# A change to a kernel

A Trainium2 kernel in Tile. Each change is traced through the code before it is run; then its result is given, and at the end why.

## The inputs

The reference program's inputs, by name, type and shape:

~~~text
x: float32 [64, 32, 256]
ctx_768: float32 [64, 257, 192]
mask_BxS2_bf1: bool [64, 257]
L0_xattn_Wq: float32 [256, 256]
L0_xattn_Wk: float32 [192, 256]
L0_xattn_Wv: float32 [192, 256]
L0_xattn_Wo: float32 [256, 256]
L0_attn_Wq: float32 [256, 256]
L0_attn_bq: float32 [256]
L0_attn_Wk: float32 [256, 256]
L0_attn_bk: float32 [256]
L0_attn_Wv: float32 [256, 256]
L0_attn_bv: float32 [256]
L0_ffn_Wr: float32 [256, 8]
L0_ffn_br: float32 [8]
L0_ffn_W1: float32 [8, 256, 1024]
L0_ffn_b1: float32 [8, 1024]
L0_ffn_W2: float32 [8, 1024, 512]
L0_ffn_b2: float32 [8, 512]
L0_ffn_W3: float32 [8, 512, 256]
L0_ffn_b3: float32 [8, 256]
~~~

## The kernel

This version passes the check below.

~~~python
from contextlib import ExitStack
import concourse.bass as bass
import concourse.tile as tile
from concourse import mybir
from concourse._compat import with_exitstack
F32 = mybir.dt.float32
I32 = mybir.dt.int32
U8 = mybir.dt.uint8
AF = mybir.ActivationFunctionType
ALU = mybir.AluOpType
AX = mybir.AxisListType
PSUM = bass.MemoryType.PSUM
DRAM = bass.MemoryType.DRAM
ET = mybir.EngineType
P = 128
FMAX = 3.4028234663852886e38
EPS = 1e-5
B, S, D = 64, 32, 256
M, CD = 257, 192
HEADS, HD = 16, 16
E, F1, F2 = 8, 1024, 512
T = B * S
NT = T // P
KL = M - 1
BG = 4
MAXT = NT + E - 1
NWA = 2 * F1 + (F1 + F2) // P
_COLS = {}
_n = 0
for _name, _w in (
    ("ident", 128),
    ("ones", 128),
    ("before", 128),
    ("band", 128),
    ("qhead", 2),
    ("own", 2),
    ("rank", E),
    ("step", NT - 1),
    ("tile", NT - 1),
    ("after", NT - 1),
    ("queue", E),
    ("row", P),
    ("column", E * NT),
    ("token", NT),
    ("here", 1),
):
    _COLS[_name] = (_n, _n + _w)
    _n += _w
NCONST = _n
PACK1 = (("clast", 3 * B), ("wk", 3 * P), ("wv", 3 * D))
PACK2 = (("wq", 2 * D), ("consts", NCONST))
PACK3 = (
    ("wo", 2 * D), ("lq", 2 * D), ("lk", 2 * D), ("lv", 2 * D), ("wr", 2 * E),
    ("bv", D), ("br", E), ("bq", 2), ("bk", 2),
)
def constants():
    import numpy as np
    c = np.zeros((P, NCONST), np.float32)
    p = np.arange(P)
    def put(name, value):
        a, b = _COLS[name]
        c[:, a:b] = value
    put("ident", p[:, None] == p[None, :])
    put("ones", 1.0)
    put("before", p[:, None] < p[None, :])
    near = (p[:, None] // S == p[None, :] // S) & (abs(p[:, None] - p[None, :]) <= 2)
    put("band", np.where(near, 0.0, FMAX))
    own = (p[:, None] // HD) % 2 == np.arange(2)[None, :]
    put("qhead", np.where(own, HD**-0.5, 0.0))
    put("own", np.where(own, -1.0, 0.0))
    put("rank", E - np.arange(E)[None, :])
    put("step", P * np.arange(1, NT)[None, :])
    put("tile", np.arange(NT - 1)[None, :])
    put("after", np.arange(1, NT)[None, :])
    put("queue", T * np.arange(E)[None, :])
    put("row", p[None, :])
    put("column", P * np.arange(E * NT)[None, :])
    put("token", P * np.arange(NT)[None, :] + p[:, None] - T)
    put("here", p[:, None])
    return c
@with_exitstack
def perceiver_layer_kernel(
    ctx: ExitStack,
    tc: tile.TileContext,
    x: bass.AP,
    ctxt: bass.AP,
    mask: bass.AP,
    pack1: bass.AP,
    pack2: bass.AP,
    pack3: bass.AP,
    WA: bass.AP,
    WB: bass.AP,
    WC: bass.AP,
    b3: bass.AP,
    out: bass.AP,
):
    nc = tc.nc
    cpool = ctx.enter_context(tc.tile_pool(name="const", bufs=1))
    keep = ctx.enter_context(tc.tile_pool(name="keep", bufs=1))
    dram = ctx.enter_context(tc.tile_pool(name="dram", bufs=1, space=DRAM))
    def packed(name, src, cols):
        t = cpool.tile([P, src.shape[1]], F32, name=name)
        views, at = {}, 0
        for key, n in cols:
            views[key] = t[:, at : at + n]
            at += n
        return t, views
    p1, v1 = packed("pack1", pack1, PACK1)
    p2, v2 = packed("pack2", pack2, PACK2)
    p3, v3 = packed("pack3", pack3, PACK3)
    k_ = {name: v2["consts"][:, a:b] for name, (a, b) in _COLS.items()}
    ident = k_["ident"]
    clast = v1["clast"].rearrange("p (r b) -> p r b", b=B)
    wk = v1["wk"].rearrange("p (r n) -> p r n", n=P)
    wv = v1["wv"].rearrange("p (r n) -> p r n", n=D)
    wq = v2["wq"].rearrange("p (c n) -> p c n", n=D)
    wo, lq, lk, lv, wr = (
        v3[name].rearrange("p (c n) -> p c n", c=2) for name in ("wo", "lq", "lk", "lv", "wr")
    )
    bv_row, br_row, bq_col, bk_col = (v3[name] for name in ("bv", "br", "bq", "bk"))
    eps_col = cpool.tile([P, 1], F32)
    nc.vector.memset(eps_col, EPS)
    xs = keep.tile([P, NT, D], F32)
    x_v = x.rearrange("(t p) d -> p t d", p=P)
    zero = cpool.tile([P, 2 * D // P], F32)
    nc.vector.memset(zero, 0.0)
    NQ = T // P
    table_x = dram.tile([T + 1, 2, D], F32, name="table_x")
    hot = cpool.tile([P, NT, E], F32, name="hot")
    before = cpool.tile([P, NT + 1, E], F32, name="before")
    nc.vector.memset(before[:, 0, :], 0.0)
    table = cpool.tile([P, E * NQ], F32, name="table")
    nc.vector.memset(table, float(T))
    psp = ctx.enter_context(tc.tile_pool(name="ps", bufs=8, space=PSUM))
    stat = ctx.enter_context(tc.tile_pool(name="stat", bufs=3))
    ctx.enter_context(
        tc.manual_schedule(engines={ET.PE, ET.DVE, ET.Activation, ET.Pool})
    )
    def bank(name, shape=(512,)):
        n = 1
        for w in shape:
            n *= w
        t = psp.tile([P, 512], F32, name=name, tag="bank")[:, 0:n]
        return t if len(shape) == 1 else t.rearrange("p (a b) -> p a b", b=shape[1])
    class Norm:
        def __init__(self):
            self.mv = stat.tile([P, 6, 2], F32, name="mv")
            self.rstd, self.var, self.half, self.nxt, self.shift = (
                stat.tile([P, 6], F32, name=part)
                for part in ("rstd", "var", "half", "nxt", "shift")
            )
        def moments(self, col, src):
            st = stat.tile([P, nc.vector.BN_STATS_DIM], F32, name="st")
            nc.vector.bn_stats(st, src)
            nc.vector.bn_aggr(self.mv[:, col, :], st)
        def root(self, c):
            nc.scalar.activation(self.nxt[:, c], self.mv[:, c, 1], AF.Sqrt, bias=eps_col)
            nc.vector.reciprocal(self.rstd[:, c], self.nxt[:, c])
            nc.vector.scalar_tensor_tensor(
                self.shift[:, c], self.mv[:, c, 0], -1.0, self.rstd[:, c], ALU.mult, ALU.mult
            )
        def newton(self, c):
            nc.vector.tensor_scalar(self.var[:, c], self.mv[:, c, 1], EPS, None, ALU.add)
            nc.vector.tensor_scalar(
                self.nxt[:, c].bitcast(I32), self.var[:, c].bitcast(I32), 1, None,
                ALU.logical_shift_right,
            )
            nc.vector.tensor_scalar(
                self.rstd[:, c].bitcast(I32), self.nxt[:, c].bitcast(I32), -1.0,
                float(0x5F3759DF), ALU.mult, ALU.add,
            )
            nc.vector.tensor_scalar(self.shift[:, c], self.mv[:, c, 0], -1.0, None, ALU.mult)
            y, w = self.rstd[:, c], self.nxt[:, c]
            nc.gpsimd.tensor_scalar(self.half[:, c], self.var[:, c], -0.5, None, ALU.mult)
            for _ in range(3):
                nc.gpsimd.tensor_tensor(w, y, y, ALU.mult)
                nc.gpsimd.tensor_tensor(w, w, self.half[:, c], ALU.mult)
                nc.gpsimd.tensor_scalar(w, w, 1.5, None, ALU.add)
                nc.gpsimd.tensor_tensor(y, y, w, ALU.mult)
            nc.gpsimd.tensor_tensor(self.shift[:, c], self.shift[:, c], y, ALU.mult)
        def apply(self, dst, src, col):
            nc.scalar.activation(
                dst, src, AF.Identity, bias=self.shift[:, col : col + 1],
                scale=self.rstd[:, col : col + 1],
            )
        def apply_v(self, dst, src, col):
            nc.vector.tensor_scalar(
                dst, src, self.rstd[:, col : col + 1], self.shift[:, col : col + 1],
                ALU.mult, ALU.add,
            )
    lw = ctx.enter_context(tc.tile_pool(name="lw", bufs=2))
    sp = ctx.enter_context(tc.tile_pool(name="sp", bufs=3))
    xnT, proj, soft, xw, rT, logits, onehots = {}, {}, {}, {}, {}, {}, {}
    def turned(srcs, split=False):
        dst = lw.tile([P, 2, 256], F32, name="xnT", bufs=3)
        ps = bank("xt", (2, 256))
        for c in range(2):
            for i, src in enumerate(srcs):
                nc.tensor.transpose(
                    ps[:, c, i * P : (i + 1) * P], src[:, c * P : (c + 1) * P], ident
                )
        if split:
            nc.vector.tensor_copy(dst[:, 0, :], ps[:, 0, :])
            nc.scalar.copy(dst[:, 1, :], ps[:, 1, :])
        else:
            nc.scalar.copy(dst, ps)
        return dst
    def tiles_of(u):
        return slice(2 * u, 2 * u + 2)
    def normed_in(u, norm, col, both=False):
        xn = lw.tile([P, 2, D], F32, name="xn")
        for i in range(2):
            (norm.apply_v if both and i else norm.apply)(
                xn[:, i, :], xs[:, 2 * u + i, :], col + i
            )
        return xn
    def turn_in(u, xn, split=False):
        xnT[u] = turned([xn[:, i, :] for i in range(2)], split)
        nc.gpsimd.tensor_tensor(
            xs[:, tiles_of(u), :], xs[:, tiles_of(u), :],
            bv_row.unsqueeze(1).to_broadcast([P, 2, D]), ALU.add,
        )
    def project_qk(u):
        xt = xnT[u]
        qT = lw.tile([P, 2, 256], F32, name="qT")
        kt = lw.tile([P, 2, 256], F32, name="akT")
        for c in range(2):
            ps = bank("am", (2, 256))
            for h, w in enumerate((lq, lk)):
                for k in range(2):
                    nc.tensor.matmul(
                        ps[:, h, :], w[:, k, c * P : (c + 1) * P], xt[:, k, :],
                        start=k == 0, stop=k == 1,
                    )
            nc.vector.tensor_scalar(
                qT[:, c, :], ps[:, 0, :], bq_col[:, c : c + 1], -(D**-0.5), ALU.add, ALU.mult
            )
            nc.scalar.activation(kt[:, c, :], ps[:, 1, :], AF.Identity, bias=bk_col[:, c : c + 1])
        proj[u] = [qT, kt]
    def project_v(u):
        xt = xnT.pop(u)
        v = lw.tile([P, 2, D], F32, name="av")
        ps = bank("av", (2, D))
        for i in range(2):
            for k in range(2):
                nc.tensor.matmul(
                    ps[:, i, :], xt[:, k, i * P : (i + 1) * P], lv[:, k, :],
                    start=k == 0, stop=k == 1,
                )
        nc.scalar.copy(v, ps)
        proj[u].append(v)
    def attend_1(u):
        qT, kt, _ = proj[u]
        ps = bank("as", (2, P))
        nmx = sp.tile([P, 2], F32, name="anmx")
        sums = sp.tile([P, 2], F32, name="asums")
        p = lw.tile([P, 2, P], F32, name="ap")
        for i in range(2):
            cols = slice(i * P, (i + 1) * P)
            for k in range(2):
                nc.tensor.matmul(
                    ps[:, i, :], qT[:, k, cols], kt[:, k, cols], start=k == 0, stop=k == 1
                )
        for i in range(2):
            nc.vector.tensor_tensor_reduce(
                out=p[:, i, :], in0=ps[:, i, :], in1=k_["band"], scale=1.0, scalar=FMAX,
                op0=ALU.add, op1=ALU.min, accum_out=nmx[:, i : i + 1],
            )
            nc.scalar.activation(
                p[:, i, :], p[:, i, :], AF.Exp, bias=nmx[:, i : i + 1], scale=-1.0,
                accum_out=sums[:, i : i + 1],
            )
        soft[u] = (p, sums)
    def attend_2(u, norm, col):
        p, sums = soft.pop(u)
        _, _, v = proj.pop(u)
        rd = sp.tile([P, 2], F32, name="ard")
        nc.vector.reciprocal(rd, sums)
        ps = bank("at", (2, P))
        for i in range(2):
            nc.tensor.transpose(ps[:, i, :], p[:, i, :], ident)
        pt = lw.tile([P, 2, P], F32, name="apt", bufs=1)
        nc.scalar.copy(pt, ps)
        w = lw.tile([P, 2, 2, D], F32, name="aw")
        o = bank("ao", (2, D))
        for i in range(2):
            nc.tensor.matmul(o[:, i, :], pt[:, i, :], v[:, i, :], start=True, stop=True)
        for i in range(2):
            nc.vector.scalar_tensor_tensor(
                w[:, i, 1, :], o[:, i, :], rd[:, i : i + 1], xs[:, 2 * u + i, :],
                ALU.mult, ALU.add,
            )
            norm.moments(col + i, w[:, i, 1, :])
        xw[u] = w
    def normed_out(u, norm, col, both=False):
        w = xw[u]
        for i in range(2):
            (norm.apply_v if both and i else norm.apply)(w[:, i, 0, :], w[:, i, 1, :], col + i)
        nc.sync.dma_start(
            out=table_x[2 * u * P : 2 * (u + 1) * P, :, :].rearrange("(t p) a d -> p t (a d)", p=P),
            in_=w.rearrange("p t a d -> p t (a d)"),
        )
    def turn_out(u, split=False):
        w = xw.pop(u)
        rT[u] = turned([w[:, i, 0, :] for i in range(2)], split)
    def route_1(u, ps, at):
        xt = rT.pop(u)
        for i in range(2):
            for c in range(2):
                nc.tensor.matmul(
                    ps[:, at + i, :], xt[:, c, i * P : (i + 1) * P], wr[:, c, :],
                    start=c == 0, stop=c == 1,
                )
    def route_2(t0, n, ps):
        def over_experts(v):
            return v.unsqueeze(2).to_broadcast([P, n, E])
        def over_tiles(v):
            return v.unsqueeze(1).to_broadcast([P, n, E])
        lg = sp.tile([P, 4, E], F32, name="lg")[:, 0:n, :]
        top = sp.tile([P, 4], F32, name="top")[:, 0:n]
        h = hot[:, t0 : t0 + n, :]
        nc.vector.tensor_tensor(lg, ps, over_tiles(br_row), ALU.add)
        nc.vector.tensor_reduce(top, lg, AX.X, ALU.max)
        nc.vector.tensor_tensor(lg, lg, over_experts(top), ALU.is_equal)
        nc.vector.tensor_tensor(lg, lg, over_tiles(k_["rank"]), ALU.mult)
        nc.vector.tensor_reduce(top, lg, AX.X, ALU.max)
        nc.vector.tensor_tensor(h, over_tiles(k_["rank"]), over_experts(top), ALU.is_equal)
        for t in range(t0, t0 + n):
            nc.gpsimd.tensor_tensor(before[:, t + 1, :], before[:, t, :], hot[:, t, :], ALU.add)
    def route_3(t0, n, last=False):
        tiles = slice(t0, t0 + n)
        ps = bank("pre", (n, E))
        flat = ps.rearrange("p t e -> p (t e)")
        nc.tensor.matmul(
            flat, k_["before"], hot[:, tiles, :].rearrange("p t e -> p (t e)"),
            start=True, stop=False,
        )
        nc.tensor.matmul(
            flat, k_["ones"], before[:, tiles, :].rearrange("p t e -> p (t e)"),
            start=False, stop=True,
        )
        at = sp.tile([P, 4, E], F32, name="at")[:, 0:n, :]
        slot = sp.tile([P, 4], F32, name="slot")[:, 0:n]
        row = sp.tile([P, 4], F32, name="row")[:, 0:n]
        n_i = sp.tile([P, 4], I32, name="n_i")[:, 0:n]
        nc.vector.tensor_tensor(
            at, ps, k_["queue"].unsqueeze(1).to_broadcast([P, n, E]), ALU.add
        )
        nc.vector.tensor_tensor(at, at, hot[:, tiles, :], ALU.mult)
        nc.vector.tensor_reduce(slot, at, AX.X, ALU.add)
        nc.vector.tensor_copy(n_i, slot)
        nc.vector.tensor_scalar(n_i, n_i, P - 1, None, ALU.bitwise_and)
        nc.vector.tensor_copy(row, n_i)
        nc.vector.tensor_tensor(slot, slot, row, ALU.subtract)
        for i in range(n):
            is_row = lw.tile([P, P], F32, name="is_row", bufs=4)
            is_col = lw.tile([P, E * NQ], F32, name="is_col", bufs=4)
            cols = nc.vector if last else nc.gpsimd
            nc.gpsimd.tensor_scalar(is_row, k_["row"], row[:, i : i + 1], None, ALU.is_equal)
            cols.tensor_scalar(
                is_col, k_["column"], slot[:, i : i + 1], k_["token"][:, t0 + i : t0 + i + 1],
                ALU.is_equal, ALU.mult,
            )
            onehots[t0 + i] = (is_row, is_col)
    def route_4(t0, n):
        ps = bank("table_ps", (P,))
        for i in range(n):
            is_row, is_col = onehots.pop(t0 + i)
            nc.tensor.matmul(ps, is_row, is_col, start=i == 0, stop=i == n - 1)
        return ps
    def enter_table(ps):
        nc.vector.tensor_tensor(table, table, ps, ALU.add)
    NP = B // 2
    with tc.tile_pool(name="xq", bufs=1) as qpool, tc.tile_pool(
        name="xin", bufs=2
    ) as inp, tc.tile_pool(name="xkv", bufs=3) as kvp, tc.tile_pool(
        name="xp", bufs=2
    ) as pp, tc.tile_pool(name="xw", bufs=2) as wp:
        qd = {}
        vlast = qpool.tile([P, NP, 2, 2], F32, name="vlast")
        def queries_in(u, norm, col, both=False):
            xn = normed_in(u, norm, col, both)
            xnT["q", u] = turned([xn[:, i, :] for i in range(2)], both)
        def queries(u):
            xt = xnT.pop(("q", u))
            qd[u] = [qpool.tile([P, 8, 2, S], F32, name=f"qd{c}", bufs=3) for c in range(2)]
            for c in range(2):
                ps = bank("q", (256,))
                for k in range(2):
                    nc.tensor.matmul(
                        ps, wq[:, k, c * P : (c + 1) * P], xt[:, k, :], start=k == 0, stop=k == 1
                    )
                q_v = ps.rearrange("p (b q) -> p b q", q=S)
                for h in range(2):
                    dst = qd[u][c][:, :, h, :]
                    sc = k_["qhead"][:, h : h + 1]
                    if h % 2:
                        nc.scalar.activation(dst, q_v, AF.Copy, scale=sc)
                    else:
                        nc.vector.tensor_scalar(dst, q_v, sc, None, ALU.mult)
        loaded = {}
        def load(g):
            ct = inp.tile([P, 3, BG, M], F32, name="ct", bufs=2)
            m8 = inp.tile([P, BG * M], U8, name="m8")
            if g == 0:
                nc.sync.dma_start(out=p1, in_=pack1)
                nc.sync.dma_start(out=ct[:, :, 0:2, :], in_=ctxt[:, :, 0 : 2 * M])
                nc.sync.dma_start(out=xs[:, 0:4, :], in_=x_v[:, 0:4, :])
                nc.sync.dma_start(out=p2, in_=pack2)
                nc.sync.dma_start(out=ct[:, :, 2:4, :], in_=ctxt[:, :, 2 * M : 4 * M])
            else:
                nc.sync.dma_start(
                    out=ct.rearrange("p r b k -> p r (b k)"),
                    in_=ctxt[:, :, g * BG * M : (g + 1) * BG * M],
                )
            nc.sync.dma_start(
                out=m8,
                in_=mask[g * BG : (g + 1) * BG, :].rearrange("b k -> (b k)").partition_broadcast(P),
            )
            loaded[g] = [ct, m8, None]
        def masks(g):
            mb = inp.tile([P, BG, M], F32, name="mb")
            nc.gpsimd.tensor_scalar(
                mb.rearrange("p b k -> p (b k)"), loaded[g][1], -FMAX, FMAX, ALU.mult, ALU.add
            )
            loaded[g][2] = mb
        cts, kT, vs, prob, pT, pvs, oT = {}, {}, {}, {}, {}, {}, {}
        def centre(n):
            cp = kvp.tile([P, 3, 2, KL], F32, name="cp")
            for r in range(3):
                for j in range(2):
                    b = 2 * n + j
                    engine = nc.vector if n == 0 and j else nc.gpsimd
                    engine.tensor_scalar(
                        cp[:, r, j, :], loaded[b // BG][0][:, r, b % BG, 0:KL],
                        -1.0, clast[:, r, b : b + 1], ALU.mult, ALU.add,
                    )
            cts[n] = cp
        def keys_mm(n):
            cp = cts[n]
            ps = [bank("k") for _ in range(2)]
            for r in range(3):
                for c in range(2):
                    h = slice(64 * c, 64 * c + 64)
                    nc.tensor.matmul(
                        ps[c], wk[h, r, :], cp[h, r, :, :].rearrange("p b k -> p (b k)"),
                        start=r == 0, stop=r == 2,
                    )
            kt = kvp.tile([P, 2, 2, KL], F32, name="kt")
            for c in range(2):
                nc.scalar.copy(kt[:, c, :, :].rearrange("p b k -> p (b k)"), ps[c])
            kT[n] = kt
        def values_mm(n):
            cp = cts.pop(n)
            ps = [bank("v") for _ in range(2)]
            for j in range(2):
                for r in range(3):
                    for t in range(2):
                        h = slice(64 * t, 64 * t + 64)
                        nc.tensor.matmul(
                            ps[t][:, j * D : (j + 1) * D], cp[h, r, j, t * P : (t + 1) * P],
                            wv[h, r, :], start=r == 0, stop=r == 2,
                        )
            v = kvp.tile([P, 2, 2, D], F32, name="v")
            for t in range(2):
                nc.scalar.copy(v[:, t, :, :].rearrange("p b d -> p (b d)"), ps[t])
            vs[n] = v
        def scores_mm(n):
            ps = [bank("s") for _ in range(4)]
            for j in range(2):
                for i in range(4):
                    r = slice(32 * i, 32 * i + 32)
                    for c in range(2):
                        nc.tensor.matmul(
                            ps[i][64 * c : 64 * c + 64, j * KL : (j + 1) * KL],
                            qd[n // 4][c][r, 2 * (n % 4) + j, :, :].rearrange("p h q -> p (h q)"),
                            kT[n][r, c, j, :],
                            start=True, stop=True,
                        )
            del kT[n]
            prob[n] = (
                ps,
                pp.tile([P, 2, 4, KL], F32, name="p", bufs=2),
                wp.tile([P, 2, 4], F32, name="nmx"),
                wp.tile([P, 2, 4], F32, name="sums"),
            )
        def numerators(n, tiles):
            ps, p, nmx, sums = prob[n]
            for k in tiles:
                j, i = divmod(k, 4)
                b = 2 * n + j
                mb = loaded[b // BG][2]
                nc.vector.tensor_tensor_reduce(
                    out=p[:, j, i, :], in0=ps[i][:, j * KL : (j + 1) * KL],
                    in1=mb[:, b % BG, 0:KL], scale=1.0, scalar=mb[:, b % BG, KL : KL + 1],
                    op0=ALU.add, op1=ALU.min, accum_out=nmx[:, j, i : i + 1],
                )
                nc.scalar.activation(
                    p[:, j, i, :], p[:, j, i, :], AF.Exp, bias=nmx[:, j, i : i + 1], scale=-1.0,
                    accum_out=sums[:, j, i : i + 1],
                )
        def last_1(n):
            _, _, nmx, _ = prob[n]
            b = 2 * n
            mb = loaded[b // BG][2]
            tail = wp.tile([P, 2, 4], F32, name="tail")
            nc.vector.tensor_tensor(
                tail, nmx, mb[:, b % BG : b % BG + 2, KL : KL + 1].to_broadcast([P, 2, 4]),
                ALU.subtract,
            )
            nc.scalar.activation(tail, tail, AF.Exp)
            return tail
        def last_2(n, tail):
            _, p, _, sums = prob[n]
            rd = wp.tile([P, 2, 4], F32, name="rd")
            nc.vector.tensor_tensor(sums, sums, tail, ALU.add)
            nc.vector.reciprocal(rd, sums)
            for j in range(2):
                for i in range(4):
                    nc.gpsimd.tensor_scalar(
                        p[:, j, i, :], p[:, j, i, :], rd[:, j, i : i + 1], 1.0, ALU.mult, ALU.mult
                    )
            prob[n] = p
        def transposed(n, parts):
            if n not in pT:
                pT[n] = wp.tile([P, 2, 2, 512], F32, name="pt")
            for k in parts:
                j, t = divmod(k, 2)
                ps = bank("t")
                for i in range(4):
                    nc.tensor.transpose(
                        ps[:, i * P : (i + 1) * P], prob[n][:, j, i, t * P : (t + 1) * P], ident
                    )
                nc.vector.tensor_copy(pT[n][:, j, t, :], ps)
        def attend(n):
            pt, v = pT.pop(n), vs.pop(n)
            del prob[n]
            pv = bank("pv")[:, 0:256].rearrange("p (c j x) -> p c j x", j=2, c=2)
            for j in range(2):
                for c in range(2):
                    for t in range(2):
                        for i in range(4):
                            at = c * P + 32 * i
                            nc.tensor.matmul(
                                pv[32 * i : 32 * i + 32, c, j, :],
                                v[:, t, j, at : at + 32],
                                pt[:, j, t, i * P + 64 * c : i * P + 64 * c + 64],
                                start=t == 0, stop=t == 1,
                            )
            pvs[n] = pv
        def own(n):
            pv = pvs.pop(n).rearrange("p c j (h q) -> p c j h q", h=2)
            if n % 2 == 0:
                oT[0] = wp.tile([P, 2, BG, S], F32, name="oT")
            tmp = wp.tile([P, 2, 2, S], F32, name="own")
            nc.vector.scalar_tensor_tensor(
                tmp, pv[:, :, :, 0, :], k_["own"][:, 0:1],
                vlast[:, n, :, :].unsqueeze(3).to_broadcast([P, 2, 2, S]), ALU.mult, ALU.add,
            )
            j = 2 * (n % 2)
            nc.vector.scalar_tensor_tensor(
                oT[0][:, :, j : j + 2, :], pv[:, :, :, 1, :],
                k_["own"][:, 1:2], tmp, ALU.mult, ALU.add,
            )
        def project_out(n):
            if n % 2 == 0:
                return
            t = n // 2
            ps = bank("wo")[:, 0:D]
            for c in range(2):
                nc.tensor.matmul(ps, oT[0][:, c, :, :].rearrange("p b q -> p (b q)"), wo[:, c, :], start=c == 0, stop=c == 1)
            nc.vector.tensor_tensor(xs[:, t, :], xs[:, t, :], ps, ALU.add)
        for g in range(2):
            load(g)
        nc.sync.dma_start(out=xs[:, 4:, :], in_=x_v[:, 4:, :])
        nc.sync.dma_start(out=p3, in_=pack3)
        nc.sync.dma_start(
            out=table_x[T : T + 1, :, :].rearrange("o a (p n) -> p (o a) n", n=D // P),
            in_=zero.rearrange("p (a n) -> p a n", a=2),
        )
        norms = {-1: Norm()}
        centre(0)
        for t in range(4):
            norms[-1].moments((t + 2) % 4, xs[:, t, :])
        norms[-1].root(slice(0, 4))
        masks(0)
        centre(1)
        keys_mm(0)
        values_mm(0)
        ps = bank("vl")
        for c in range(2):
            for r in range(3):
                nc.tensor.matmul(
                    ps[:, c * B : (c + 1) * B], wv[0:64, r, c * P : (c + 1) * P],
                    clast[0:64, r, :], start=r == 0, stop=r == 2,
                )
        nc.vector.tensor_copy(
            vlast.rearrange("p n c j -> p c n j"),
            ps[:, 0 : 2 * B].rearrange("p (c n j) -> p c n j", c=2, j=2),
        )
        queries_in(0, norms[-1], 2, True)
        queries(0)
        NU = NT // 2
        norms[0] = Norm()
        def between(m, entered):
            k, r = divmod(m, 4)
            if r == 0:
                if k >= 1:
                    norms[k] = Norm()
                if k <= 5:
                    norms[k].moments(0, xs[:, 2 * (k + 2), :])
                if 1 <= k <= NU:
                    norms[k].moments(2, xs[:, 2 * (k - 1), :])
                if 0 <= k - 2 <= NU - 3:
                    project_v(k - 2)
                    attend_1(k - 2)
                if 0 <= k - 3 <= NU - 3:
                    logits[k - 3] = bank("lg", (2, E))
                    route_1(k - 3, logits[k - 3], 0)
                    route_2(2 * (k - 3), 2, logits.pop(k - 3))
            if r == 1:
                if k <= 5:
                    norms[k].moments(1, xs[:, 2 * (k + 2) + 1, :])
                if 1 <= k <= NU:
                    norms[k].moments(3, xs[:, 2 * (k - 1) + 1, :])
                if 0 <= k - 2 <= NU - 3:
                    attend_2(k - 2, norms[k], 4)
                if k <= 7:
                    norms[k].newton(slice(0 if k <= 5 else 2, 2 if k == 0 else 4 if k == 1 else 6))
                if 1 <= k + 1 <= NU - 1:
                    queries_in(k + 1, norms[k - 1], 0)
                if 0 <= k - 3 <= NU - 3:
                    route_3(2 * (k - 3), 2)
            if r == 2:
                if 0 <= k - 1 <= NU - 2:
                    turn_in(k - 1, entered)
                if 1 <= k + 1 <= NU - 1:
                    queries(k + 1)
                if 0 <= k - 3 <= NU - 3:
                    enter_table(route_4(2 * (k - 3), 2))
            if r == 3:
                if 0 <= k - 1 <= NU - 2:
                    project_qk(k - 1)
                if 0 <= k - 2 <= NU - 3:
                    turn_out(k - 2)
        for n in range(-1, NP + 1):
            m = n + 1
            k, r = divmod(m, 4)
            entered = None
            if m < NP:
                if m % 2 == 0 and m // 2 + 2 < B // BG:
                    load(m // 2 + 2)
                if m % 2 == 1 and m // 2 + 1 < B // BG:
                    masks(m // 2 + 1)
                if m + 2 < NP:
                    centre(m + 2)
                scores_mm(m)
                numerators(m, range(0, 4))
            if 0 <= n - 1:
                attend(n - 1)
                own(n - 1)
            if m < NP:
                numerators(m, (4,))
            if m + 1 < NP:
                keys_mm(m + 1)
            if m < NP:
                numerators(m, range(5, 8))
                tail = last_1(m)
            if m + 1 < NP:
                values_mm(m + 1)
            if r == 2 and 0 <= k - 1 <= NU - 2:
                entered = normed_in(k - 1, norms[k], 2)
            if r == 3 and 0 <= k - 2 <= NU - 3:
                normed_out(k - 2, norms[k], 4)
            if 0 <= n < NP:
                transposed(n, (0,))
            if m < NP:
                last_2(m, tail)
            if 0 <= n < NP:
                transposed(n, (1, 2, 3))
            if 0 <= n - 1:
                project_out(n - 1)
            between(m, entered)
    fw = ctx.enter_context(tc.tile_pool(name="fw", bufs=3))
    weights = {}
    def fetch(j, e):
        wa = fw.tile([P, NWA], F32, name="wa")
        wb = fw.tile([P, F1 // P, F2], F32, name="wb")
        wc = fw.tile([P, F2 // P, D], F32, name="wc")
        bo = fw.tile([P, D], F32, name="bo")
        one = slice(e, e + 1) if isinstance(e, int) else bass.ds(e, 1)
        nc.sync.dma_start(out=wa, in_=WA[one, :, :].rearrange("o p n -> p (o n)"))
        nc.sync.dma_start(out=bo, in_=b3[one, :].to_broadcast([P, D]))
        nc.sync.dma_start(
            out=wb.rearrange("p c n -> p (c n)"), in_=WB[one, :, :].rearrange("o p n -> p (o n)")
        )
        nc.sync.dma_start(
            out=wc.rearrange("p c n -> p (c n)"), in_=WC[one, :, :].rearrange("o p n -> p (o n)")
        )
        weights[j] = (wa, wb, wc, bo)
    fetch(0, 0)
    u, v = NU - 2, NU - 1
    norm = norms[NU]
    norm.root(slice(2, 4))
    xn = normed_in(v, norm, 2, True)
    project_v(u)
    attend_1(u)
    enter_table(route_4(2 * (u - 1), 2))
    turn_in(v, xn, True)
    attend_2(u, norm, 0)
    norm.newton(slice(0, 2))
    project_qk(v)
    project_v(v)
    attend_1(v)
    normed_out(u, norm, 0)
    turn_out(u)
    ps = bank("lg", (4, E))
    route_1(u, ps, 0)
    attend_2(v, norm, 4)
    norm.root(slice(4, 6))
    normed_out(v, norm, 4, True)
    fetch(1, 1)
    fetch(2, 2)
    turn_out(v, True)
    route_1(v, ps, 2)
    route_2(2 * u, 4, ps)
    route_3(2 * u, 4, True)
    table_ps = route_4(2 * u, 4)
    fp = ctx.enter_context(tc.tile_pool(name="fp", bufs=2))
    rp = ctx.enter_context(tc.tile_pool(name="rp", bufs=1))
    token = rp.tile([P, MAXT], I32, name="token")
    firsts = slice(0, E * NQ, NQ)
    nc.vector.tensor_tensor(token[:, 0:E], table[:, firsts], table_ps[:, firsts], ALU.add)
    enter_table(table_ps)
    gathered = {}
    def gather(j):
        xt = fp.tile([P, 2, D], F32, name="xt", bufs=3)
        nc.gpsimd.indirect_dma_start(
            out=xt.rearrange("p a d -> p (a d)"),
            out_offset=None,
            in_=table_x.rearrange("t a d -> t (a d)"),
            in_offset=bass.IndirectOffsetOnAxis(ap=token[:, j : j + 1], axis=0),
            bounds_check=T,
        )
        gathered[j] = xt
    def turn(j):
        xt = gathered[j]
        ps = bank("xt", (2, P))
        for c in range(2):
            nc.tensor.transpose(ps[:, c, :], xt[:, 0, c * P : (c + 1) * P], ident)
        xT = fp.tile([P, 2, P], F32, name="xT")
        nc.vector.tensor_copy(xT, ps)
        return xT
    def rest():
        ps = bank("cnt", (E,))
        nc.tensor.matmul(ps, k_["ones"], before[:, NT, :], start=True, stop=True)
        n = NQ - 1
        cnt = rp.tile([P, E], F32, name="cnt")
        nc.vector.tensor_copy(cnt, ps)
        more = rp.tile([P, E, n], F32, name="more")
        nc.vector.tensor_tensor(
            more, cnt.unsqueeze(2).to_broadcast([P, E, n]),
            k_["step"].unsqueeze(1).to_broadcast([P, E, n]), ALU.is_gt,
        )
        tiles = rp.tile([P, E], F32, name="tiles")
        nc.vector.tensor_reduce(tiles, more, AX.X, ALU.add)
        ends = rp.tile([P, E], F32, name="ends")
        nc.vector.tensor_copy(ends[:, 0:1], tiles[:, 0:1])
        for e in range(1, E):
            nc.vector.tensor_tensor(
                ends[:, e : e + 1], ends[:, e - 1 : e], tiles[:, e : e + 1], ALU.add
            )
        past = rp.tile([P, n, E - 1], F32, name="past")
        nc.vector.tensor_tensor(
            past, k_["tile"].unsqueeze(2).to_broadcast([P, n, E - 1]),
            ends[:, 0 : E - 1].unsqueeze(1).to_broadcast([P, n, E - 1]), ALU.is_ge,
        )
        ex_f = rp.tile([P, n], F32, name="ex_f")
        nc.vector.tensor_reduce(ex_f, past, AX.X, ALU.add)
        ex = rp.tile([P, n], I32, name="ex")
        nc.vector.tensor_copy(ex, ex_f)
        nc.vector.tensor_tensor(
            past, past, tiles[:, 0 : E - 1].unsqueeze(1).to_broadcast([P, n, E - 1]), ALU.mult
        )
        col = rp.tile([P, n], F32, name="col")
        nc.vector.tensor_reduce(col, past, AX.X, ALU.add)
        nc.vector.scalar_tensor_tensor(col, ex_f, float(NQ), col, ALU.mult, ALU.subtract)
        nc.vector.tensor_tensor(col, col, k_["after"], ALU.add)
        pick = rp.tile([P, n], F32, name="pick")
        nc.vector.tensor_scalar(pick, col, k_["here"], None, ALU.is_equal)
        ps = bank("tableT", (P,))
        nc.tensor.transpose(ps, table, ident)
        tableT = rp.tile([P, P], F32, name="tableT")
        nc.scalar.copy(tableT, ps)
        ps = bank("pick", (n,))
        nc.tensor.matmul(ps, tableT, pick, start=True, stop=True)
        nc.vector.tensor_copy(token[:, E:MAXT], ps)
        return ex
    gather(0)
    gather(1)
    xT, h2_of = {0: turn(0)}, {}
    ex = None
    def last(j):
        _, _, wc, bo = weights.pop(j)
        xt, h2 = gathered.pop(j), h2_of.pop(j)
        xb = fp.tile([P, D], F32, name="xb")
        nc.gpsimd.tensor_tensor(xb, xt[:, 1, :], bo, ALU.add)
        ps = bank("y", (D,))
        for c in range(F2 // P):
            nc.tensor.matmul(ps, h2[:, c, :], wc[:, c, :], start=c == 0, stop=c == F2 // P - 1)
        y = fp.tile([P, D], F32, name="y")
        nc.vector.tensor_tensor(y, ps, xb, ALU.add)
        nc.gpsimd.indirect_dma_start(
            out=out[:, :],
            out_offset=bass.IndirectOffsetOnAxis(ap=token[:, j : j + 1], axis=0),
            in_=y,
            in_offset=None,
            bounds_check=T - 1,
            oob_is_err=False,
        )
    for j in range(MAXT):
        if j > 0 and j + 3 < MAXT:
            if j + 3 < E:
                fetch(j + 3, j + 3)
            else:
                i = j + 3 - E
                fetch(j + 3, nc.sync.value_load(ex[0:1, i : i + 1], min_val=0, max_val=E - 1))
        wa, wb, _, _ = weights[j]
        x_j = xT.pop(j)
        h1 = fp.tile([P, F1 // P, P], F32, name="h1")
        for f in range(0, F1 // P, 4):
            ps = bank("f1", (4, P))
            for i in range(4):
                for c in range(2):
                    at = c * F1 + (f + i) * P
                    nc.tensor.matmul(
                        ps[:, i, :], wa[:, at : at + P], x_j[:, c, :], start=c == 0, stop=c == 1
                    )
            for i in range(4):
                at = 2 * F1 + f + i
                nc.scalar.activation(h1[:, f + i, :], ps[:, i, :], AF.Gelu, bias=wa[:, at : at + 1])
        if j == 0:
            ex = rest()
            fetch(3, 3)
        else:
            last(j - 1)
        if j + 1 < MAXT:
            xT[j + 1] = turn(j + 1)
        if j + 2 < MAXT:
            gather(j + 2)
        h2 = fp.tile([P, F2 // P, P], F32, name="h2")
        for f in range(F2 // P):
            ps = bank("f2", (P,))
            for c in range(F1 // P):
                nc.tensor.matmul(
                    ps, wb[:, c, f * P : (f + 1) * P], h1[:, c, :],
                    start=c == 0, stop=c == F1 // P - 1,
                )
            at = 2 * F1 + F1 // P + f
            nc.scalar.activation(h2[:, f, :], ps, AF.Gelu, bias=wa[:, at : at + 1])
        h2_of[j] = h2
    last(MAXT - 1)
def laid_out(inputs):
    import numpy as np
    a = {k: np.ascontiguousarray(v) for k, v in inputs.items()}
    biases = np.concatenate(
        [a["L0_ffn_b1"].reshape(E, F1 // P, P), a["L0_ffn_b2"].reshape(E, F2 // P, P)], axis=1
    )
    def by_row(w):
        e, k, n = w.shape
        return np.ascontiguousarray(w.reshape(e, k // P, P, n).transpose(0, 2, 1, 3).reshape(e, P, -1))
    ct = a["ctx_768"].transpose(2, 0, 1).reshape(3, 64, B, M).transpose(1, 0, 2, 3)
    ct = np.concatenate([ct, ct], axis=0)
    wk = a["L0_xattn_Wk"].reshape(3, 64, 2, P).transpose(2, 1, 0, 3).reshape(P, 3, P)
    wv = a["L0_xattn_Wv"].reshape(3, 64, D).transpose(1, 0, 2)
    def halves(w):
        return w.reshape(2, P, -1).transpose(1, 0, 2).reshape(P, -1)
    def rows(v):
        return np.broadcast_to(v[None, :], (P, v.shape[0]))
    def pack(*parts):
        return np.ascontiguousarray(np.concatenate([p.reshape(P, -1) for p in parts], axis=1))
    return {
        "x": a["x"].reshape(T, D),
        "ctxt": np.ascontiguousarray(ct.reshape(P, 3, B * M)),
        "mask": a["mask_BxS2_bf1"].view(np.uint8),
        "pack1": pack(ct[:, :, :, M - 1], wk, np.concatenate([wv, wv], axis=0)),
        "pack2": pack(halves(a["L0_xattn_Wq"]), constants()),
        "pack3": pack(
            halves(a["L0_xattn_Wo"]), halves(a["L0_attn_Wq"]), halves(a["L0_attn_Wk"]),
            halves(a["L0_attn_Wv"]), halves(a["L0_ffn_Wr"]), rows(a["L0_attn_bv"]),
            rows(a["L0_ffn_br"]), halves(a["L0_attn_bq"]), halves(a["L0_attn_bk"]),
        ),
        "WA": np.ascontiguousarray(
            np.concatenate([by_row(a["L0_ffn_W1"]), biases.transpose(0, 2, 1)], axis=2)
        ),
        "WB": by_row(a["L0_ffn_W2"]),
        "WC": by_row(a["L0_ffn_W3"]),
        "b3": a["L0_ffn_b3"],
    }
def kernel(**inputs):
    import concourse.bacc as bacc
    from concourse.bass_utils import run_bass_kernel_spmd
    nc = bacc.Bacc("TRN2", target_bir_lowering=False, num_devices=1)
    arrays, args = {}, []
    for name, a in laid_out(inputs).items():
        arrays[f"in_{name}"] = a
        args.append(
            nc.dram_tensor(f"in_{name}", a.shape, mybir.dt.from_np(a.dtype), kind="ExternalInput").ap()
        )
    args.append(nc.dram_tensor("out_x", (T, D), F32, kind="ExternalOutput").ap())
    with tile.TileContext(nc) as tc:
        perceiver_layer_kernel(tc, *args)
    r = run_bass_kernel_spmd(nc, [arrays], core_ids=[0])
    return r.results[0]["out_x"].reshape(B, S, D)
~~~

## The check

Each version is built for the chip and then run in the instruction-level simulator with its race detector on. The run must end, and the outputs must be finite and agree with the reference within bounds. A version can fail by a data race, a semaphore race, a deadlock, NaN or inf, wrong values, a read of memory that it has not written, or a refusal by the build. The simulator fills memory that was never written with NaN and refuses most reads of bytes that still belong to an earlier tile. Tile gives a tile its slot at its first write; tiles of one tag take their slots in the order in which the code first writes them, while other ready work may be reordered; a deadlock over slots is found when the kernel is built. The race detector takes semaphore waits and drains, with what follows from them, as order. Queue order serves between TensorE's matmuls and transposes, except in the row-tile case below; on another engine it does not order a compute instruction's write after an earlier compute instruction's read, whatever the distance. It also counts as data races, when nothing orders them, two engines on one PSUM bank and 32-partition quadrant, reads included; two matmuls from different row tiles of one tiling mode into one bank and quadrant; and two Pool instructions in which different Q7 cores both read or both write the same 16 partitions, the cores being counted from each operand's start partition. A wait on an engine's compute instruction covers its earlier compute instructions. Most reads of SBUF or PSUM bytes last written under another tensor's name are refused, padding included.

## Change 1, to the kernel above

~~~diff
--- before.py
+++ after.py
@@ -751,16 +751,20 @@
         xT = fp.tile([P, 2, P], F32, name="xT")
         nc.vector.tensor_copy(xT, ps)
         return xT
-    def rest():
+    NX = NQ - 1
+    def rest_1():
         ps = bank("cnt", (E,))
         nc.tensor.matmul(ps, k_["ones"], before[:, NT, :], start=True, stop=True)
-        n = NQ - 1
         cnt = rp.tile([P, E], F32, name="cnt")
         nc.vector.tensor_copy(cnt, ps)
-        more = rp.tile([P, E, n], F32, name="more")
+        ps = bank("tableT", (P,))
+        nc.tensor.transpose(ps, table, ident)
+        tableT = rp.tile([P, P], F32, name="tableT")
+        nc.scalar.copy(tableT, ps)
+        more = rp.tile([P, E, NX], F32, name="more")
         nc.vector.tensor_tensor(
-            more, cnt.unsqueeze(2).to_broadcast([P, E, n]),
-            k_["step"].unsqueeze(1).to_broadcast([P, E, n]), ALU.is_gt,
+            more, cnt.unsqueeze(2).to_broadcast([P, E, NX]),
+            k_["step"].unsqueeze(1).to_broadcast([P, E, NX]), ALU.is_gt,
         )
         tiles = rp.tile([P, E], F32, name="tiles")
         nc.vector.tensor_reduce(tiles, more, AX.X, ALU.add)
@@ -770,39 +774,70 @@
             nc.vector.tensor_tensor(
                 ends[:, e : e + 1], ends[:, e - 1 : e], tiles[:, e : e + 1], ALU.add
             )
-        past = rp.tile([P, n, E - 1], F32, name="past")
+        past = rp.tile([P, NX, E - 1], F32, name="past")
         nc.vector.tensor_tensor(
-            past, k_["tile"].unsqueeze(2).to_broadcast([P, n, E - 1]),
-            ends[:, 0 : E - 1].unsqueeze(1).to_broadcast([P, n, E - 1]), ALU.is_ge,
-        )
-        ex_f = rp.tile([P, n], F32, name="ex_f")
+            past, k_["tile"].unsqueeze(2).to_broadcast([P, NX, E - 1]),
+            ends[:, 0 : E - 1].unsqueeze(1).to_broadcast([P, NX, E - 1]), ALU.is_ge,
+        )
+        ex_f = rp.tile([P, NX], F32, name="ex_f")
         nc.vector.tensor_reduce(ex_f, past, AX.X, ALU.add)
-        ex = rp.tile([P, n], I32, name="ex")
-        nc.vector.tensor_copy(ex, ex_f)
+        ex = rp.tile([P, NX + 1], I32, name="ex")
+        nc.vector.tensor_copy(ex[:, 0:NX], ex_f)
+        nc.vector.tensor_scalar(ex[:, NX : NX + 1], ends[:, E - 1 : E], float(E), None, ALU.add)
         nc.vector.tensor_tensor(
-            past, past, tiles[:, 0 : E - 1].unsqueeze(1).to_broadcast([P, n, E - 1]), ALU.mult
-        )
-        col = rp.tile([P, n], F32, name="col")
+            past, past, tiles[:, 0 : E - 1].unsqueeze(1).to_broadcast([P, NX, E - 1]), ALU.mult
+        )
+        col = rp.tile([P, NX], F32, name="col")
         nc.vector.tensor_reduce(col, past, AX.X, ALU.add)
         nc.vector.scalar_tensor_tensor(col, ex_f, float(NQ), col, ALU.mult, ALU.subtract)
         nc.vector.tensor_tensor(col, col, k_["after"], ALU.add)
-        pick = rp.tile([P, n], F32, name="pick")
+        pick = rp.tile([P, NX], F32, name="pick")
         nc.vector.tensor_scalar(pick, col, k_["here"], None, ALU.is_equal)
-        ps = bank("tableT", (P,))
-        nc.tensor.transpose(ps, table, ident)
-        tableT = rp.tile([P, P], F32, name="tableT")
-        nc.scalar.copy(tableT, ps)
-        ps = bank("pick", (n,))
+        return ex, tableT, pick
+    def rest_2(tableT, pick):
+        ps = bank("pick", (NX,))
         nc.tensor.matmul(ps, tableT, pick, start=True, stop=True)
         nc.vector.tensor_copy(token[:, E:MAXT], ps)
-        return ex
     gather(0)
     gather(1)
-    xT, h2_of = {0: turn(0)}, {}
-    ex = None
-    def last(j):
-        _, _, wc, bo = weights.pop(j)
-        xt, h2 = gathered.pop(j), h2_of.pop(j)
+    xT, h1_of, h2_of = {0: turn(0)}, {}, {}
+    def fetch_at(j):
+        if j < E:
+            fetch(j, j)
+        elif j < MAXT:
+            fetch(j, nc.sync.value_load(ex[0:1, j - E : j - E + 1], min_val=0, max_val=E - 1))
+    def first(j):
+        wa, x_j = weights[j][0], xT.pop(j)
+        h1 = fp.tile([P, F1 // P, P], F32, name="h1")
+        for f in range(0, F1 // P, 4):
+            ps = bank("f1", (4, P))
+            for i in range(4):
+                for c in range(2):
+                    at = c * F1 + (f + i) * P
+                    nc.tensor.matmul(
+                        ps[:, i, :], wa[:, at : at + P], x_j[:, c, :], start=c == 0, stop=c == 1
+                    )
+            for i in range(4):
+                at = 2 * F1 + f + i
+                nc.scalar.activation(h1[:, f + i, :], ps[:, i, :], AF.Gelu, bias=wa[:, at : at + 1])
+        h1_of[j] = h1
+    def second(j):
+        wa, wb, _, _ = weights[j]
+        h1 = h1_of.pop(j)
+        h2 = fp.tile([P, F2 // P, P], F32, name="h2")
+        for f in range(F2 // P):
+            ps = bank("f2", (P,))
+            for c in range(F1 // P):
+                nc.tensor.matmul(
+                    ps, wb[:, c, f * P : (f + 1) * P], h1[:, c, :],
+                    start=c == 0, stop=c == F1 // P - 1,
+                )
+            at = 2 * F1 + F1 // P + f
+            nc.scalar.activation(h2[:, f, :], ps, AF.Gelu, bias=wa[:, at : at + 1])
+        h2_of[j] = h2
+    def third(j):
+        _, _, wc, bo = weights[j]
+        xt, h2 = gathered[j], h2_of[j]
         xb = fp.tile([P, D], F32, name="xb")
         nc.gpsimd.tensor_tensor(xb, xt[:, 1, :], bo, ALU.add)
         ps = bank("y", (D,))
@@ -818,48 +853,40 @@
             bounds_check=T - 1,
             oob_is_err=False,
         )
-    for j in range(MAXT):
-        if j > 0 and j + 3 < MAXT:
-            if j + 3 < E:
-                fetch(j + 3, j + 3)
-            else:
-                i = j + 3 - E
-                fetch(j + 3, nc.sync.value_load(ex[0:1, i : i + 1], min_val=0, max_val=E - 1))
-        wa, wb, _, _ = weights[j]
-        x_j = xT.pop(j)
-        h1 = fp.tile([P, F1 // P, P], F32, name="h1")
-        for f in range(0, F1 // P, 4):
-            ps = bank("f1", (4, P))
-            for i in range(4):
-                for c in range(2):
-                    at = c * F1 + (f + i) * P
-                    nc.tensor.matmul(
-                        ps[:, i, :], wa[:, at : at + P], x_j[:, c, :], start=c == 0, stop=c == 1
-                    )
-            for i in range(4):
-                at = 2 * F1 + f + i
-                nc.scalar.activation(h1[:, f + i, :], ps[:, i, :], AF.Gelu, bias=wa[:, at : at + 1])
+    def tile_of(j):
+        first(j)
         if j == 0:
-            ex = rest()
-            fetch(3, 3)
-        else:
-            last(j - 1)
+            fetch_at(3)
+        if j > 0:
+            third(j - 1)
         if j + 1 < MAXT:
             xT[j + 1] = turn(j + 1)
         if j + 2 < MAXT:
             gather(j + 2)
-        h2 = fp.tile([P, F2 // P, P], F32, name="h2")
-        for f in range(F2 // P):
-            ps = bank("f2", (P,))
-            for c in range(F1 // P):
-                nc.tensor.matmul(
-                    ps, wb[:, c, f * P : (f + 1) * P], h1[:, c, :],
-                    start=c == 0, stop=c == F1 // P - 1,
-                )
-            at = 2 * F1 + F1 // P + f
-            nc.scalar.activation(h2[:, f, :], ps, AF.Gelu, bias=wa[:, at : at + 1])
-        h2_of[j] = h2
-    last(MAXT - 1)
+        second(j)
+    for j in range(NT):
+        if j > 0:
+            fetch_at(j + 3)
+        tile_of(j)
+        if j == 0:
+            ex, tableT, pick = rest_1()
+        if j == 1:
+            rest_2(tableT, pick)
+    used = nc.values_load(
+        ex[0:1, NX : NX + 1], engines=[ET.PE, ET.DVE, ET.Activation, ET.Pool, ET.SP],
+        min_val=NT, max_val=MAXT,
+    )
+    def more_tiles(j):
+        if j == MAXT:
+            third(j - 1)
+            return
+        with tc.If(used > j) as cmp:
+            fetch_at(j + 3)
+            tile_of(j)
+            more_tiles(j + 1)
+        with cmp.Else():
+            third(j - 1)
+    more_tiles(NT)
 def laid_out(inputs):
     import numpy as np
     a = {k: np.ascontiguousarray(v) for k, v in inputs.items()}
~~~

### Trace

1. Diff hunks in order.
 - `rest()` becomes `rest_1()` and `rest_2()`. The `tableT` transpose and ScalarE copy move ahead of the `more` chain, and `n` becomes `NX`. `ex` grows from 15 to 16 int32 columns, the last holding `ends[:, E-1:E] + E`. `rest_2` does the `pick` matmul and writes `token[:, E:MAXT]`.
 - The loop body is cut into `fetch_at`, `first`, `second` and `third`. `third` indexes `weights`, `gathered` and `h2_of` where `last` popped them.
 - `tile_of(j)` runs first, third(j-1), turn, gather and second. A Python loop covers j = 0..15.
 - `values_load` puts `ex[0:1, 15:16]` in a register on five engines. `more_tiles(16)` nests `tc.If(used > j)`, with an `Else` holding `third(j - 1)`.
 - Tags touched: `wa`, `wb`, `wc`, `bo` (fw, 3 slots); `xt` (3); `h1`, `h2`, `xT`, `xb`, `y` (2); `bank` (8).

2. Constants. T = 2048, so NT = NQ = 16, MAXT = 23 and NX = 15. `token` has 23 columns, and columns 8..22 are 15 wide, matching the `pick` output. The highest expert index read is `ex[0:1, 14:15]`, for j = 22. Column 15 is a different byte range and is written before `values_load`. These close.

3. Is `used` the right count? `more` counts the steps 128, 256, ..., 1920 strictly below each count, which is ceil(cnt/128) - 1 for a non-empty expert and 0 for an empty one. `ends[:, 7]` sums these. Adding 8 gives one tile per expert plus the extras. The minimum is 16, since 2048 rows need 16 tiles of 128. The maximum is floor((2048 + 8*127)/128) = 23. So `min_val=NT, max_val=MAXT` holds. The skipped tiles are those past the last extra tile, which hold no real rows. Values close.

4. New operand legality. `nc.vector.tensor_scalar(ex[:, NX : NX + 1], ends[:, E - 1 : E], float(E), None, ALU.add)` reads fp32 SBUF, writes int32 SBUF and uses an immediate. The sums are small integers, exact in fp32. The form closes.

5. Is `token[:, E:MAXT]` late? `rest_2` runs after `tile_of(1)`. The first use of column 8 is `gather(8)`, in `tile_of(6)`. `ex` is first loaded by `fetch_at(8)`, before tile 5, while `rest_1` runs after tile 0. `table` is complete at `enter_table(table_ps)`, before both. Closed by `if j == 1: rest_2(tableT, pick)`.

6. Python scope: `ex` is assigned in the j = 0 trip of the enclosing function, and `fetch_at` reads it as a closure only for j >= 8. Bound in time.

7. Weight slots in the flat part. Each fw tag has 3 slots, so fetch j+3 reuses the slot of fetch j. `wa` and `wb` of j are last read in `second(j)`. `wc` and `bo` of j are last read in `third(j)`, which is issued inside `tile_of(j + 1)`. First trips: `fetch_at(3)` follows `first(0)`, and its `wc` write must wait for `third(0)` in tile 1. `fetch_at(4)` precedes tile 1, and its `wc` waits for `third(1)` in tile 2. Middle trip: before tile 8, `fetch_at(11)` writes `wc` only after `third(8)` in tile 9. In straight-line code the DMA queue can wait while the compute engines proceed to `third(j)`, because nothing before `third(j)` needs fetch j+3. No cycle through tile 14: `fetch_at(17)` waits for `third(14)`, which lies in tile 15, still flat.

8. Last flat trip, j = 15. `fetch_at(18)` sits before `tile_of(15)`, outside every `If`. Its `wc` and `bo` need the slots of `wc(15)` and `bo(15)`, since tiles 15, 16 and 17 hold the 3 slots of each tag and 15's are released first. Who reads `wc(15)` last? `third(15)`. Where is it? No call remains in the flat loop: `tile_of(15)` issues `third(14)`. The calls are in `more_tiles(16)`: one in `tile_of(16)` under `with tc.If(used > j) as cmp:`, the other in its `Else`. So the slot is free only after instructions inside the conditional.

9. Can the outer DMA wait until then? A Tile `If` is scheduled as a discrete unit, and nothing outside is interleaved with its inside. So the `wc(18)` write must come wholly before the j = 16 conditional or wholly after it.
 - Before: the slot still belongs to `wc(15)`, whose readers in the conditional have not been scheduled. Not free.
 - After: `third(18)` reads `wc(18)`. It is reached in `more_tiles(19)`, nested in 18, 17 and 16, hence inside the same conditional, which would then read an unwritten tile. The read-after-write dependency forbids that.
 The conditional needs `wc(18)`, and `wc(18)` needs a release from inside the conditional. The cycle does not depend on the value of `used`.

10. Does the same hold one level in? At j = 16, `fetch_at(19)` is in the 16 block. Its `wc` needs `third(16)`, found only in the 17 block or that block's `Else`, while `third(19)` reads it inside the nested 17 block. The same cycle recurs for 20, 21 and 22.

11. Other rotating tags across the boundary. `gather(17)` in tile 15 reuses `xt(14)`, last read by `third(14)`, which precedes it. `h2(15)` reuses `h2(13)`, read by `third(13)` in tile 14. `turn(16)` writes `xT(16)` over `xT(14)`, read in `first(14)`. `h1(15)` reuses `h1(13)`, read in `second(13)`. All are released in flat code, so `wc` and `bo` alone carry the fault.

12. Could another failure come first? The single-group PSUM uses are unchanged in form: `start` opens each group, and the moved `tableT` bank is its own tile. Indirect stores keep their bounds. Races or wrong values need a kernel that builds. The flat loop alone gives no failure.

13. Weighing. The certain fault is the slot cycle on `wc` and `bo` between `fetch_at(18)`, outside the conditional, and `third(15)`, inside it. It is met while the kernel is scheduled, before any simulation, on every input. What remains uncertain is whether the builder treats branch boundaries or the new register load in some other way. The forecast is a deadlock over slots found at build.

Verdict before the run: it deadlocks (chance of passing: 10 in 100).

### Result

The version deadlocked.

~~~text
DeadlockException: Deadlock detected!
Tile bo_8111 (needed by I-8113, InstDMACopy from kernel.py::693) is waiting for a slot of tag 'bo' (without tag= or offset=, a tile's tag is its name) of pool 'fw' (bufs=3); all of that tag's slots are held by bo_7793, bo_7899, bo_8005.
If the tiles on a line above must be live at the same time, raise bufs= for their tag or give some of them another tag.
  line 938, in kernel: with tile.TileContext(nc) as tc:
~~~

## Trying a fix

Steps 8 to 10 found this. `bo_8111`, needed by the DMA I-8113, is likely `bo` of `fetch_at(18)`; `bo_7793`, `bo_7899` and `bo_8005` are likely tiles 15 to 17, filling tag `bo` (bufs=3). A repair must keep each rotating tile's reads on its allocation's side of every branch.

~~~diff
--- before.py
+++ after.py
@@ -860,11 +860,11 @@
         if j > 0:
             third(j - 1)
-        if j + 1 < MAXT:
+        if j + 1 < NT:
             xT[j + 1] = turn(j + 1)
-        if j + 2 < MAXT:
+        if j + 2 < NT:
             gather(j + 2)
         second(j)
     for j in range(NT):
-        if j > 0:
+        if 0 < j < NT - 3:
             fetch_at(j + 3)
         tile_of(j)
@@ -873,4 +873,5 @@
         if j == 1:
             rest_2(tableT, pick)
+    third(NT - 1)
     used = nc.values_load(
         ex[0:1, NX : NX + 1], engines=[ET.PE, ET.DVE, ET.Activation, ET.Pool, ET.SP],
@@ -879,12 +880,13 @@
     def more_tiles(j):
         if j == MAXT:
-            third(j - 1)
             return
-        with tc.If(used > j) as cmp:
-            fetch_at(j + 3)
-            tile_of(j)
+        with tc.If(used > j):
+            fetch_at(j)
+            gather(j)
+            xT[j] = turn(j)
+            first(j)
+            second(j)
+            third(j)
             more_tiles(j + 1)
-        with cmp.Else():
-            third(j - 1)
     more_tiles(NT)
 def laid_out(inputs):
~~~

Flat code now fetches, gathers and finishes tiles 0 to 15 only. Each conditional block allocates its own `wa`, `wb`, `wc`, `bo`, `xt`, `xT`, `h1` and `h2` and reads them before the nested block, so no slot waits across a branch and no `Else` is needed. No pool grows. The remaining risk is what the deadlock hid: seven nested branches, the five-engine register load, and synchronisation when a branch is skipped. Chance of passing: 70 in 100.

The patched version passed the check.

The run confirms that the patch cures the fault; it was not run on a chip. The three hunks around the branches were run only together. Tiles 16 to 22 lose the early fetch, gather and turn. "no slot waits across a branch" is false: `fetch_at(19)` reuses the slots read by `third(16)` three blocks out. That wait can end, because `third(16)` comes before the nested `If`. "must" is too strong: a tile may be read across a branch where no later tile needs its slot before the whole `If` is done.

## Why change 1 failed

Tile releases a tile only after all its accessors and schedules an `If` as one unit. A tile that the unit reads, and that is first written before the unit, therefore cannot take the slot of a tile whose last reader lies inside the unit or in its `Else`. Inside one body the slot of a tile whose accesses all lie there, its first write included, can pass on once its last reader is done, as the patched version shows. `bo(18)` and `wc(18)` are written before the conditional and read inside it, and they need slots that `third(15)` inside it still holds. Before the change there was no conditional: `last(j)` was issued in flat code for every tile, so a fetch written ahead of it could wait for it.

On a chip. The build stops while the instructions are being ordered, so no program exists and nothing reaches a chip.

The trace in hindsight. The forecast was right. Steps 8 and 9 decided it: `fetch_at(18)` outside the conditional, `third(15)` inside.

Step 11 is false in "`wc` and `bo` alone carry the fault". `third(15)` in the `Else` also reads `xt(15)` and `h2(15)`, so their releases wait for it too. `gather(18)` and the first write of `h2(17)` lie in the `If` body and need those slots. These would likely block as well; not run. The patched version issues `third(NT - 1)` in flat code and has no `Else`, so both are released before the first conditional.

The result settles the doubt in step 13 about branch boundaries. Step 10's inner cycles are not run.

To carry over. When a software-pipelined loop with rotating tiles is moved partly under `tc.If`, list every reader of each tile, those in `Else` included. Check that the first write of the later tile that takes its slot, if it is not in the other arm, can follow all those readers, either later in the same flat code or branch body, nested blocks included, where the earlier tile's first write and all its readers lie directly in that code or body, or after the whole unit.
